# A change to a kernel

A Trainium2 kernel in raw Bass. Each change is traced through the code before it is run; then its result is given, and at the end why.

## The inputs

From the reference program:

~~~python
kernel_name = 'mk_flamingo_gated_d4_seqx_r8_a27d3c'
~~~

The reference program's inputs, by name, type and shape:

~~~text
x: float32 [32, 128, 128]
ctx_1024: float32 [32, 128, 128]
mask_BxSxS2_ff0: float32 [32, 128, 128]
mask_BxS2_ik0: int32 [32, 128]
g_xattn: float32 [4]
g_ffn: float32 [4]
L0_xattn_wq: float32 [128, 128]
L0_xattn_bq: float32 [128]
L0_xattn_wk: float32 [128, 128]
L0_xattn_bk: float32 [128]
L0_xattn_wv: float32 [128, 128]
L0_xattn_bv: float32 [128]
L0_xattn_wo: float32 [128, 128]
L0_xattn_bo: float32 [128]
L0_ffn_w1: float32 [512, 128]
L0_ffn_w2: float32 [128, 512]
L1_ffn_w_gate: float32 [512, 128]
L1_ffn_w_up: float32 [512, 128]
L1_ffn_w_down: float32 [128, 512]
L2_xattn_w_q: float32 [128, 128]
L2_xattn_w_kv: float32 [128, 16]
L2_xattn_w_concat: float32 [128, 128]
L2_ffn_switch_w: float32 [128, 8]
L2_ffn_switch_b: float32 [8]
L2_ffn_w1: float32 [8, 128, 512]
L2_ffn_b1: float32 [8, 512]
L2_ffn_w2: float32 [8, 512, 128]
L2_ffn_b2: float32 [8, 128]
L3_xattn_WQ: float32 [128, 128]
L3_xattn_WK: float32 [128, 128]
L3_xattn_WV: float32 [128, 128]
L3_xattn_WO: float32 [128, 128]
L3_ffn_W_exp: float32 [128, 512]
L3_ffn_b_exp: float32 [512]
L3_ffn_up_weights: float32 [9, 256, 2, 2]
L3_ffn_up_bias: float32 [512]
L3_ffn_down_weights: float32 [9, 256, 2, 2]
L3_ffn_W_con: float32 [512, 128]
L3_ffn_b_con: float32 [128]
L3_ffn_down_bias: float32 [128]
~~~

## The kernel

This version passes the check below. Parts that the changes do not touch are left out, as marked.

~~~python
from contextlib import ExitStack
import concourse.bass as bass
from concourse import mybir
ALU = mybir.AluOpType
ACT = mybir.ActivationFunctionType
AX = mybir.AxisListType
F32 = mybir.dt.float32
BF16 = mybir.dt.bfloat16
F16 = mybir.dt.float16
I32 = mybir.dt.int32
P = 128
NT = 32
# ... lines 13 to 17 left out
NQ = NT // QT
NP = NT // 2
HID = 512
NC = HID // P
NE = 8
# ... lines 23 to 29 left out
PART_ROWS = (NE + 1) * REGION
# ... lines 31 to 45 left out
LAST_PHASE = "F3"
ORDER = ["L0", "F0", "L1", "F1", "L2", "F2", "L3", "F3"]
def gated_layers(nc, A, out, q_scratch, v_scratch, o_scratch, slot_in, slot_out):
    phases = ORDER[:ORDER.index(LAST_PHASE) + 1]
    ctx = ExitStack()
    with ctx:
# ... lines 52 to 101 left out
        switch_w = sb("switch_w", [P, NE])
        switch_b = sb("switch_b", [P, NE])
# ... lines 104 to 124 left out
        con_nat = early[:, 0:HID].rearrange("p (n d) -> p n d", d=P)
        moe_w2 = sb("moe_w2", [P, NE, NC, P])
        con_bias = sb("con_bias", [P, 2, P])
# ... lines 128 to 130 left out
        up_row = sb("up_row", [1, HID])
        w_down = sb("w_down", [P, NC, P])
        quant_src = [bf_up[:, i // 2, i % 2, :] for i in range(4)] + [w_down[:, :, :].rearrange("p c d -> p (c d)")]
# ... lines 134 to 198 left out
        gate = sb("gate", [P, NT])
# ... lines 200 to 217 left out
        def shared_name(name):
            phase, _, signal = name.partition("_")
            if phase in ("a", "L1", "F3") and signal in ("xn", "xt", "xe"):
                return "tile_" + signal, {"a": 0, "L1": NQ, "F3": NQ + NT}[phase]
# ... lines 222 to 227 left out
            if name in ("a_qp", "F3_hp"):
                return "tile_proj", (phase == "F3") * 2 * NQ
            if phase in ("F0", "F1"):
                return "bit_" + signal, (phase == "F1" and signal != "hm") * NT
            return name, 0
        def S(name):
            name = shared_name(name)[0]
            if name not in s:
                s[name] = sem(name)
            return s[name]
# ... lines 238 to 244 left out
        def live(u, n=NT):
            return not isinstance(u, int) or 0 <= u < n
        def each_tile(eng, body, lead=1, tail=1, n=NT, loop_from=LOOP_FROM):
            for t in range(-lead, loop_from):
                body(t, t % 2)
            loop_to = n - max(2, 2 * ((lead + 1) // 2))
            with eng.Fori(loop_from, loop_to - 1, 2) as i:
                body(i, 0)
                body(i + 1, 1)
            for t in range(loop_to, n + tail):
                body(t, t % 2)
        def tile_of(buf, t):
            return buf[:, bass.ds(t * P, P)]
        def column(buf, t):
# ... lines 259 to 265 stand in the diff
        NORMS = {"F0": 0, "L1": NT, "F1": 2 * NT, "L2": 3 * NT, "L3": 4 * NT, "F3": 5 * NT}
        SIZES_FROM, SCALES_IN, QUANTISED_FROM = 9, 15, 17
        CON_AT, DOWN_FROM = 9, 12
        TENSOR_BETWEEN = {12: range(-X_LEAD, -5), 13: (-5,), 14: (-4, -3)}
        SCALAR_BETWEEN = {11: range(-X_LEAD, -6), 12: (-6, -5), 13: (-4, -3)}
        R_XT, R_HOT, R_RANK, R_ROW = 7, 10, 11, 12
        ROUTE_BEFORE = {-2: NT + 2, 5: NT + 3, 6: NT + 4, 7: NT + 5, 8: NT + 6, 9: NT + 7, 11: NT + 8}
        SECOND_TABLE_FROM, TRANSPOSED_AT, MASKS_FROM = 12, 13, 16
        RETURN_FROM = 30
        LAST_HEAD = {NS - 10: range(-X_LEAD, -6), NS - 6: (-6,), NS - 5: (-5,), NS - 4: (-4,), NS - 3: (-3,)}
        def first_of(quad_no):
            return quad_no % (NQ // PARTS) == 0
        def slots_before(part, i):
# ... lines 279 to 283 left out
        def iterations(layer):
            return range(-1 - PROJECT if layer == "L0" else -X_LEAD, NT + (R_ROW - QT + 1 if layer == "L2" else ATT[layer]["lag"]))
        def quad_done(t, after):
            return (t - after) // QT if (t - after) % QT == 0 and 0 <= (t - after) // QT < NQ else None
# ... lines 288 to 292 left out
        def xt_bank(layer, u):
            return bank[5 if layer == "F0" and u < 3 else 6]
        def bit_pairs(layer):
            return NP if layer == "F1" else 0
# ... lines 297 to 301 left out
        def _(sp):
            tok = "b s d -> s b d"
            def layer0_weight(i, name):
                sp.dma_start(l0_nat[:, i, :], A[name]).then_inc(S("w_l0"), 16)
            def chunk_load(c):
                first, last = CHUNKS[c]
                b, columns = slice(QT * first, QT * last), slice(QT * first * P, QT * last * P)
                sp.dma_start(x[:, columns].rearrange("p (b d) -> p b d", d=P),
                             A["x"][b].rearrange(tok)).then_inc(S(f"chunk_in{c}"), 16)
                if c == 0:
                    layer0_weight(2, "L0_xattn_wv")
                    layer0_weight(1, "L0_xattn_wk")
                    layer0_weight(3, "L0_xattn_wo")
                sp.dma_start(context[:, columns].rearrange("p (b d) -> p b d", d=P),
                             A["ctx_1024"][b].rearrange(tok)).then_inc(S(f"ctx_in_o_back{c}"), 16)
            layer0_weight(0, "L0_xattn_wq")
            for c in range(4):
# ... lines 319 to 334 stand in the diff
                                 A["L2_xattn_w_kv"][:, i * DH:(i + 1) * DH].unsqueeze(1).broadcast_to([P, NH, DH])
                                 ).then_inc(S("w_att"), 16)
                sp.dma_start(l2_wo[:, :], A["L2_xattn_w_concat"]).then_inc(S("w_att"), 16)
                sp.dma_start(l3_wq[:, :], A["L3_xattn_WQ"]).then_inc(S("w_att"), 16)
                sp.dma_start(l3_wkv[:, 0, :], A["L3_xattn_WK"]).then_inc(S("w_att"), 16)
                sp.dma_start(l3_wkv[:, 1, :], A["L3_xattn_WV"]).then_inc(S("w_att"), 16)
# ... lines 341 to 351 stand in the diff
                    u = t - 2
                    if live(u):
                        wait(sp, "t_on", u + 1)
                        sp.dma_start(o_scratch[u].rearrange("h i d -> i h d"),
                                     o_tok[:, u % 2, :].rearrange("i (h d) -> i h d", d=DH)
                                     ).then_inc(S(f"L0_oo{u % 2}"), 16)
                    u = t - 3
                    if live(u):
                        wait(sp, f"L0_oo{u % 2}", 16 * (u // 2 + 1))
                        past(sp, "t_ot", u - 3)
                        sp.dma_start(o_back[:, u % 4, :], o_scratch[u].rearrange("h (r c) d -> (h r) (c d)", r=8)
                                     ).then_inc(S(f"ctx_in_o_back{u % 4}"), 16)
                    c = quad(t, 8)
# ... lines 365 to 368 left out
                    if c is not None:
                        past(sp, "t_xt", c - 1)
                        sp.wait_ge(S(f"q_out_slot_in{c % 2}"), 16 * (c // 2 + 1))
# ... lines 372 to 375 left out
                    if c is not None:
                        past(sp, "t_pv", 2 * (QT * c - QT))
                        sp.wait_ge(S(f"st_v{c % 2}"), 16 * (c // 2 + 1))
                        sp.dma_start(vals[:, c % 2 * QT:c % 2 * QT + QT, :, 0:DH].rearrange("k j h d -> k (j h) d"),
                                     v_scratch[QT * c:QT * c + QT].rearrange("u h i d -> i (u h) d")
                                     ).then_inc(S(f"L0_v{c % 2}"), 16)
                    c = t + PROJECT
                    if live(c, NQ):
                        rows = slice(QT * c, QT * c + QT)
                        for n, (scratch, stage, name) in enumerate(((q_scratch, stage_q, "q_out_slot_in"),
                                                                    (v_scratch, stage_v, "st_v"))):
                            sp.wait_ge(S("a_qv"), 2 * c + n + 1)
                            past(sp, f"{name}{c % 2}", 16 * (c // 2))
# ... lines 389 to 397 stand in the diff
            sp.wait_ge(S("wq_ready"), 5)
            sp.dma_start(bf_up[:, 0, 0, :], A["L3_ffn_W_exp"]).then_inc(S("w_f3"), 16)
# ... lines 400 to 405 stand in the diff
                for first, last, of in ((0, NE, slice(0, NE)), (NE, NE + 1, slice(NE - 1, NE))):
                    table = expert_w[first:last]
                    sp.dma_start(table[:, :, 0:HID], A["L2_ffn_w1"][of]).then_inc(S("w_table"), 16)
                    sp.dma_start(table[:, :, HID + NC:HID + BW],
                                 A["L2_ffn_b2"][of].unsqueeze(1).broadcast_to([last - first, P, P])
                                 ).then_inc(S("w_table"), 16)
                    for e in range(first, last):
                        sp.dma_start(expert_w[e, :, HID:HID + NC],
                                     A["L2_ffn_b1"][min(e, NE - 1)].rearrange("(c p) -> p c", p=P),
                                     allow_slow_non_contiguous=True).then_inc(S("w_table"), 16)
                sp.wait_ge(S("zero_set"), 1)
                n = ROWS // P // NE
                for i in range(NE):
                    sp.dma_start(expert_rows[i * n * P:(i + 1) * n * P, :].rearrange("(r p) d -> p r d", p=P),
                                 over_blocks(zeros[:, :], n)).then_inc(S("zeroed"), 16)
            if "L2" in phases:
                sp.wait_ge(S("L1_pv"), NT)
            if "F2" in phases:
# ... lines 424 to 433 left out
                for s_no in range(NS):
# ... lines 435 to 443 left out
                    sp.wait_ge(S(f"q_out_slot_in{s_no % 2}"), 16 * (NQ // 2 + s_no // 2))
                    part = s_no // NS_PART
                    row = sp.value_load(row_int[0:1, s_no:s_no + 1], min_val=part * PART_ROWS,
                                        max_val=(part + 1) * PART_ROWS - P)
                    sp.dma_start(slot_x[:, s_no % RING, :], expert_rows[bass.ds(row, P), :]
                                 ).then_inc(S(f"q_out_slot_in{s_no % 2}"), 16)
                    past(sp, "G_yo", s_no - WEIGHT_RING + 1)
                    past(sp, f"w1_in{s_no % 2}", 16 * (s_no // 2))
                    sp.dma_start(weight_ring[:, s_no % WEIGHT_RING, :],
                                 expert_w[bass.ds(row // REGION - part * (NE + 1), 1)].rearrange("e d f -> (e d) f")
                                 ).then_inc(S(f"w1_in{s_no % 2}"), 16)
                returned_rows(1)
            done = {"L0": "L0_res", "F0": "F0_res", "L1": "L1_res", "F1": "F1_res", "L2": "L2_res",
                    "F2": "B_res", "L3": "L3_res", "F3": "F3_res"}[LAST_PHASE]
            before = 0
            if LAST_PHASE in ("L0", "L2", "L3"):
                done, before = "t_res", NT * ATT[LAST_PHASE]["number"]
# ... lines 461 to 469 left out
        def _(pool):
# ... lines 471 to 535 left out
            pool.wait_ge(S("a_xn"), NQ)
# ... lines 537 to 539 left out
            def butterfly_weights(n):
                src = A["L3_ffn_down_weights"][STAGES - 1 - n] if n < STAGES else A["L3_ffn_up_weights"][n - STAGES]
                pool.dma_start(bf_w[:, n % 2, :],
                               src.rearrange("k i j -> (k i j)").unsqueeze(0).broadcast_to([P, 1024])
                               ).then_inc(S(f"bf_in{n % 2}"), 16)
            def butterfly_step(k):
# ... lines 546 to 562 left out
                if i < 4:
                    c = i if up else (0, 2, 1, 3)[i]
                    weight = wv[:, c].unsqueeze(1).broadcast_to([P, 2, HID // 2 // w_n, w_n]) if up else wv[:, c]
# ... lines 566 to 584 left out
                pool.tensor_copy(rows[:, :, 1, :], left).then_inc(S("t_na"), 1)
                pool.wait_ge(S("t_na"), done + 3)
                pool.tensor_tensor(rows[:, :, 2, :], left, rows[:, :, 1, :], ALU.subtract).then_inc(S("t_na"), 1)
            n_butterfly = 0
            def butterfly_steps(n, last_stage):
                nonlocal n_butterfly
                for _ in range(n):
                    if n_butterfly < 6 * last_stage:
                        butterfly_step(n_butterfly)
                        n_butterfly += 1
            def down_begins():
                for i in range(2):
                    pool.wait_ge(S(f"q_out_slot_in{i}"), 16 * NQ // 2)
# ... lines 598 to 604 stand in the diff
                butterfly_weights(STAGES)
                butterfly_weights(STAGES + 1)
            def beside_last_attention():
                for v in range(NT):
                    split_maxima(2 * NT, v)
                    if v == 7:
                        norms(6 * NT, 16, 24, keep_scale=True)
                    elif v == 12:
                        norms(6 * NT, 24, NT, keep_scale=True)
                    elif v == 18:
                        norms(7 * NT, 0, 8)
                    elif v > 8:
                        butterfly_steps(3, 2 * STAGES)
                norms(7 * NT, 8, 24)
                norms(7 * NT, 24, NT)
            def quantised_weight(i, operation):
                own, inverse = quant_src[i], quant_inv[:, i:i + 1]
                if i == 0:
                    pool.wait_ge(S("wscale"), 1)
                if operation == 0:
                    link(pool.tensor_scalar(own, own, inverse, MAGIC, ALU.mult, ALU.add))
                elif operation == 1:
                    link(pool.tensor_scalar(own, own, -MAGIC, 1.0, ALU.add, ALU.mult))
# ... lines 628 to 635 stand in the diff
                    pool.wait_ge(S("con_T"), 1)
                if v >= DOWN_FROM:
                    butterfly_steps(3, STAGES)
                if 0 <= v - QUANTISED_FROM < 15:
                    quantised_weight(*divmod(v - QUANTISED_FROM, 3))
            for first, last in ((0, 8), (8, 24), (24, NT)):
                norms(NT, first, last)
            def rounded_F1(stats_before):
                pairs, steps = bit_pairs("F1"), NP + 2
                for j in range(-4, NP):
                    u, v = j + 4, j + 2
                    inv = small[:, j % 2, 8:12]
                    if live(u, NP) or live(v, NP):
                        pool.wait_ge(S("bit_inv"), steps + j + 5)
                    if live(u, NP):
# ... lines 651 to 656 left out
                    if j >= 3 and j % 4 == 3 and j < NP - 1:
# ... lines 658 to 672 left out
            if "F2" in phases:
# ... lines 674 to 680 left out
                def rows_of_quad(c):
                    pool.wait_ge(S("R_cnt"), c + 1)
                    first = starts_0[:, c // (NQ // PARTS), :] if first_of(c) else starts[:, QT, :]
# ... lines 684 to 688 left out
                    if first_of(c + 1):
                        link(pool.tensor_copy(ends[:, c // (NQ // PARTS), :], starts[:, QT, :]))
# ... lines 691 to 703 left out
                for c in range(NQ):
                    norm_of_quad(c)
                    if 1 <= c < NQ - 1:
                        rows_of_quad(c - 1)
                        scatter(c - 1)
                for s_no in range(NS):
# ... lines 710 to 714 left out
                    if s_no == 3:
                        rows_of_quad(NQ - 2)
                    elif s_no == 5:
                        scatter(NQ - 2)
                    elif s_no == 7:
                        rows_of_quad(NQ - 1)
                    elif s_no == 9:
                        scatter(NQ - 1)
# ... lines 723 to 739 left out
        def _(act):
            def row(name):
                return A[name].unsqueeze(0).broadcast_to([P, A[name].shape[0]])
            act.dma_start(gates[:, 0:4], row("g_xattn")).then_inc(S("gates_in"), 16)
            act.dma_start(gates[:, 4:8], row("g_ffn")).then_inc(S("gates_in"), 16)
            act.dma_start(bq_row[:, :], row("L0_xattn_bq")).then_inc(S("bias_in"), 16)
            act.dma_start(bv_row[:, :], row("L0_xattn_bv")).then_inc(S("bias_in"), 16)
            act.dma_start(bo_row[:, :], row("L0_xattn_bo")).then_inc(S("bias_in"), 16)
            act.dma_start(bk_row[:, :], row("L0_xattn_bk")).then_inc(S("bias_in"), 16)
            act.wait_ge(S("gates_in"), 32)
            act.activation(tgate[:, :], gates[:, :], ACT.Tanh).then_inc(S("tgate"), 1)
            def project(c):
                n = c + 1
                if live(n, NQ):
# ... lines 754 to 760 left out
                if live(c, NQ):
# ... lines 762 to 764 left out
                    if c < NQ // 2:
                        act.activation(contextT[:, QT * P * c:QT * P * (c + 1)], bank[2 + c % 2], ACT.Copy
                                       ).then_inc(S("a_ctxT"), 1)
            def attention(layer):
                number, own, lag = ATT[layer]["number"], layer != "L0", ATT[layer]["lag"]
                tiles, quads = number * NT, number * NQ
                own_quads = quads - NQ
                if not own:
                    act.wait_ge(S("one_head"), 1)
                def quad_bank(c):
                    return bank[2] if layer == "L2" and c == 0 else bank[5]
# ... lines 776 to 794 left out
                def iteration(t):
# ... lines 796 to 826 left out
                    u, w = t - lag, t - R_XT
                    if layer == "L2" and live(w):
# ... lines 829 to 833 left out
                    if layer == "L2" and live(w):
# ... lines 835 to 864 left out
            def bit_ffn(layer, gated, steps, next_iteration=None):
                pairs = bit_pairs(layer)
                for j in steps:
                    u = j + 3
                    if live(u, NP):
                        for r in range(2):
                            act.wait_ge(S("bit_hp"), 2 * (pairs + u) + r + 1)
                            if gated:
                                past(act, "bit_hm", 2 * (u - 1) + r + 1)
                                g = act.activation(bit_gate[:, r, :], bank[2 * r], ACT.Silu,
                                                   scale=small[:, u % 2, 12 + r:13 + r])
                            else:
                                past(act, "bit_ht", pairs + u - 1)
                                g = act.activation(bit_hid[:, 2 * (u % 2) + r, :], bank[2 * (u % 2) + r], ACT.Gelu,
                                                   scale=small[:, u % 2, 12 + r:13 + r])
                            g.then_inc(S("bit_ge"), 1)
                    u = j + 5
                    if live(u, NP):
                        past(act, "bit_qx", pairs + u - 1)
                        act.wait_ge(S("norms"), NORMS[layer] + 2 * u + 2)
                        for n in (2 * u, 2 * u + 1):
                            m = act.activation(xn_quad[:, n % 4, :], tile_of(x, n), ACT.Identity,
                                               bias=shift[:, n:n + 1], scale=rstd[:, n:n + 1])
                        m.then_inc(S("bit_xn"), 1)
                    u = j + 4
                    if live(u, NP):
                        act.wait_ge(S("bit_xt"), pairs + u + 1)
                        past(act, "bit_hp", 2 * (pairs + u - 1))
                        act.activation(xqT_bf[:, u % 2, :], xt_bank(layer, u).bitcast(F16)[:, 0:2 * P], ACT.Copy,
                                       bias=-HALF_ZERO).then_inc(S("bit_xe"), 1)
                    v = j + 2
                    if live(v, NP):
                        act.wait_ge(S("bit_ht"), pairs + v + 1)
                        past(act, "bit_yp", pairs + v - 1)
                        act.activation(bit_hidT[:, v % 2, :], bank[4 + v % 2].bitcast(F16)[:, 0:2 * HID], ACT.Copy,
                                       bias=-HALF_ZERO).then_inc(S("bit_he"), 1)
                    if next_iteration is not None and j in SCALAR_BETWEEN:
                        if j == min(SCALAR_BETWEEN):
                            act.wait_ge(S("bit_qx"), 2 * NP)
                        for t in SCALAR_BETWEEN[j]:
                            next_iteration(t)
# ... lines 906 to 913 stand in the diff
                        wait(act, "L1_xt", t + 4)
                        wait(act, "L1_sp", t + 2)
                        act.activation(xnT[:, 1 - p, :], bank[1 - p][:, 0:P], ACT.Copy).then_inc(S("L1_xe"), 1)
                    if live(t + 1):
                        wait(act, "L1_nm", t + 2)
                        wait(act, "L1_tp", t)
                        wait(act, "L1_r", 2 * t)
                        act.activation(hid2[:, 1 - p, 0:P], hid[:, 1 - p, 0:P], ACT.Exp,
                                       bias=small[:, 1 - p, 0:1],
                                       accum_out=small[:, 1 - p, 1:2]).then_inc(S("L1_ex"), 1)
                    if live(t):
                        wait(act, "L1_tp", t + 1)
                        wait(act, "L1_pv", t - 1)
                        act.activation(oT[:, p, :], bank[4 + p][:, 0:P], ACT.Copy).then_inc(S("L1_te"), 1)
                each_tile(act, l1, lead=3)
            if "F1" in phases:
                iteration = attention("L2")
                bit_ffn("F1", True, range(-5, NP), iteration)
            if "L2" in phases:
                for t in range(-2, NT + 2):
                    iteration(t)
            if "F2" in phases:
                last_iteration = attention("L3")
                def routing_weights(part):
                    at = slice(part * NT_PART, (part + 1) * NT_PART)
                    act.wait_ge(S("R_hot"), (part + 1) * NQ // PARTS)
# ... lines 940 to 960 left out
            if "L3" in phases:
# ... lines 962 to 965 left out
            if "F3" in phases:
# ... lines 967 to 982 left out
        def _(pe):
# ... lines 984 to 991 left out
            def project(c):
                n = c + 1
                if live(n, NQ):
# ... lines 995 to 1003 left out
                if live(c, NQ):
# ... lines 1005 to 1013 left out
                        m = pe.matmul(bank[7][:, j * P:(j + 1) * P], tile_of(contextT, QT * c + j),
                                      l0_T[:, 2, :], start=True, stop=True)
                    m.then_inc(S("a_qp"), 1)
                if c == 0:
                    for j in range(QT):
                        m = pe.matmul(bank[6][:, j * P:(j + 1) * P], tile_of(contextT, j), l0_T[:, 1, :],
                                      start=True, stop=True)
                    m.then_inc(S("t_kp"), 1)
            def attention(layer):
                number, own = ATT[layer]["number"], layer != "L0"
                lag, masked = ATT[layer]["lag"], layer == "L3"
                tiles, quads = number * NT, number * NQ
                own_tiles, own_quads = tiles - NT, quads - NQ
                pe.wait_ge(S("pool_set"), SET_VALS)
                pe.wait_ge(S("fut"), 5)
                if own:
                    pe.wait_ge(S("w_att"), 16 * 8)
                def quad_bank(c):
                    return bank[2] if layer == "L2" and c == 0 else bank[5]
                wq, wk, wv, wo = {
                    "L0": (None, l0_T[:, 1, :], None, l0_T[:, 3, :]),
                    "L2": (l2_wq[:, :], l2_wkv[:, 0, :], l2_wkv[:, 1, :], l2_wo[:, :]),
                    "L3": (l3_wq[:, :], l3_wkv[:, 0, :], l3_wkv[:, 1, :], l3_wo[:, :])}[layer]
                def group(buf, u, g):
                    at = slice(u % QT * P, u % QT * P + P)
                    rows = slice(HR * g, HR * g + HR)
                    return buf[rows, u // QT % 2, at] if len(buf.shape) == 3 else buf[rows, u // QT % 2, :, at]
                def pair_of_scores(u, g, v, f):
                    if live(u):
                        pe.wait_ge(S("t_q23"), 2 * (quads + u // QT + 1))
                        pe.wait_ge(S("t_q01"), 2 * (quads + u // QT + 1))
                        past(pe, "t_ex", 2 * (tiles + u) + g)
                    if live(v):
# ... lines 1047 to 1101 left out
                def iteration(t):
                    u, w = t - lag, t - R_XT
                    routed = layer == "L2" and live(w)
                    if layer == "L2" and t == -6:
                        pe.wait_ge(S("bit_ge"), 2 * 2 * NP)
                    if layer == "L2" and t == -3:
                        pe.wait_ge(S("bit_hm"), 2 * NP)
                    if layer == "L2" and t == 0:
# ... lines 1110 to 1114 left out
                    if not own and t == -2:
                        pe.wait_ge(S("a_qv"), 2 * NQ)
# ... lines 1117 to 1121 left out
                    if layer == "L2":
# ... lines 1123 to 1128 left out
                            pe.wait_ge(S(f"ctx_in_o_back{u % 4}"), 16 * (u // 4 + 2))
                        past(pe, "t_oe", tiles + u)
                        pe.transpose(bank[7][:, 0:P], o_tok[:, u % 2, :] if own else o_back[:, u % 4, :], ident[:, :]
                                     ).then_inc(S("t_ot"), 1)
                    if routed:
                        pe.wait_ge(S("R_xn"), w + 1)
                        past(pe, "t_oe", done(u))
                        pe.transpose(bank[7][:, 2 * P:3 * P], ring[:, w % ROUTE_RING, 0:P], ident[:, :]).then_inc(S("R_xt"), 1)
                    if live(t + 1):
                        pe.wait_ge(S("t_na"), 4 * (tiles + t + 2))
                        past(pe, "t_nm", tiles + t + 1)
                        past(pe, "t_on", done(t - 1))
                        past(pe, "t_res", done(u))
# ... lines 1142 to 1148 stand in the diff
                        m.then_inc(S("wT"), 1)
                    if not own and t == CON_AT + 1:
                        pe.wait_ge(S("con_T"), 1)
                    c = quad(t, 6)
                    if c is not None:
                        if own:
                            pe.wait_ge(S("t_xn"), own_tiles + QT * (c + 1))
                            past(pe, "t_ve", own_quads + c)
                        else:
                            pe.wait_ge(S(f"L0_q{c % 2}"), 16 * (c // 2 + 1))
                        past(pe, "t_kn", quads + c)
                        for j in range(QT):
                            m = pe.transpose(quad_bank(c)[:, j * P:(j + 1) * P],
# ... lines 1162 to 1183 left out
                        pe.wait_ge(S("t_oe"), tiles + u + 1)
# ... lines 1185 to 1196 left out
                    if routed:
                        pe.wait_ge(S("R_xe"), w + 1)
                        past(pe, "t_oe", done(u + 1))
                        pe.matmul(bank[7][:, P:P + NE], xnT[:, w % 2, :], switch_w[:, :], start=True, stop=True
                                  ).then_inc(S("R_lp"), 1)
                    c = quad_done(t, R_RANK)
                    if layer == "L2" and c is not None:
# ... lines 1204 to 1213 left out
                    if own and c is not None:
# ... lines 1215 to 1219 left out
                        if layer == "L2" and c == 0:
# ... lines 1221 to 1224 left out
            def quantised_weights(layer, gated):
                for i in (0, 1, 2):
                    if i == 1 and not gated:
                        continue
                    n = {("F0", 0): 1, ("F0", 2): 2, ("F1", 0): 3, ("F1", 1): 4, ("F1", 2): 5}[layer, i]
# ... lines 1230 to 1236 left out
            def bit_ffn(layer, gated, steps, next_iteration=None):
                pairs = bit_pairs(layer)
                for j in steps:
                    u = j + 3
                    if live(u, NP):
# ... lines 1242 to 1253 left out
                    if live(v, NP):
# ... lines 1255 to 1263 left out
                    if live(u, NP):
# ... lines 1265 to 1271 left out
                    if live(v, NP):
                        pe.wait_ge(S("bit_hq"), pairs + v + 1)
                        past(pe, "bit_he", pairs + v - 1)
                        for r in range(2):
                            for c in range(NC):
                                at = r * HID + c * P
                                m = pe.transpose(bank[4 + v % 2].bitcast(F16)[:, at:at + P],
                                                 low_halves(bit_hid[:, 2 * (v % 2) + r, c * P:(c + 1) * P]),
                                                 ident_half[:, :])
                        m.then_inc(S("bit_ht"), 1)
                    if next_iteration is not None and j in TENSOR_BETWEEN:
                        for t in TENSOR_BETWEEN[j]:
                            next_iteration(t)
# ... lines 1285 to 1295 stand in the diff
                        wait(pe, "L1_xn", t + 4)
                        wait(pe, "L1_xe", t + 2)
                        pe.transpose(bank[1 - p][:, 0:P], xn[:, 1 - p, :], ident[:, :]).then_inc(S("L1_xt"), 1)
                    if live(t + 2):
                        wait(pe, "L1_xe", t + 3)
                        wait(pe, "L1_sm", t + 1)
                        pe.matmul(bank[2 + p][:, 0:P], xnT[:, p, :], tile_of(contextT, t + 2), start=True,
                                  stop=True).then_inc(S("L1_sp"), 1)
                    if live(t):
                        wait(pe, "L1_ex", t + 1)
                        wait(pe, "L1_te", t - 1)
                        pe.transpose(bank[4 + p][:, 0:P], hid2[:, p, 0:P], ident[:, :]).then_inc(S("L1_tp"), 1)
                    if live(t - 1):
                        wait(pe, "L1_te", t)
                        wait(pe, "L1_res", t - 2)
                        pe.matmul(bank[7 - p][:, 0:P], oT[:, 1 - p, :], tile_of(context, t - 1), start=True,
                                  stop=True).then_inc(S("L1_pv"), 1)
                each_tile(pe, l1, lead=3)
            if "F1" in phases:
                pe.wait_ge(S("L1_res"), NT)
                quantised_weights("F1", True)
                iteration = attention("L2")
                bit_ffn("F1", True, range(-4, NP), iteration)
            if "L2" in phases:
                for t in range(-2, NT + 2):
                    iteration(t)
            if "F2" in phases:
                last_iteration = attention("L3")
                pe.wait_ge(S("t_ve"), NQ)
                pe.wait_ge(S("w_moe"), 16 * 2)
                w2 = moe_w2[:, :, :, :].rearrange("f e c d -> f (e c d)")
                expert = {}
                def load_expert(t):
                    if t == NS_PART:
                        pe.wait_ge(S("R_slots"), 2)
                    if 0 <= t < NS:
                        expert[t] = pe.value_load(expert_int[0:1, t:t + 1], min_val=0, max_val=NE - 1)
                def last_weights():
                    pe.wait_ge(S("mask_f"), 1)
                    pe.wait_ge(S("R_cnt"), NQ)
                    for i in range(1 + HG):
                        m = pe.transpose(bank[7][:, i * NT:(i + 1) * NT], mask_f[:, i * P:(i + 1) * P],
                                         ident[0:NT, 0:NT])
                    m.then_inc(S("wT"), 1)
                pe.wait_ge(S("w_exp"), 16)
                pe.wait_ge(S("R_slots"), 1)
                pe.wait_ge(S("t_mx"), 2 * 2 * NT)
                pe.wait_ge(S("t_ex"), 2 * 2 * NT)
                for t in range(-2, NS + 1):
# ... lines 1345 to 1352 left out
                    if live(t + 2, NS):
                        pe.wait_ge(S(f"q_out_slot_in{t % 2}"), 16 * (NQ // 2 + (t + 2) // 2 + 1))
# ... lines 1355 to 1379 left out
            if "L3" in phases:
                for t in range(-2, iterations("L3").stop):
                    last_iteration(t)
            if "F3" in phases:
# ... lines 1384 to 1390 left out
                pe.wait_ge(S("up_row"), 1)
                for c in range(NC):
                    m = pe.matmul(bank[1][:, c:c + 1], up_row[0:1, c * P:(c + 1) * P], ones[0:1, 0:1],
# ... lines 1394 to 1419 left out
        def _(dve):
# ... lines 1421 to 1463 left out
            def project(c):
# ... lines 1465 to 1467 left out
                if live(c, NQ):
                    if c >= NQ // 2:
# ... lines 1470 to 1483 left out
            def attention(layer):
                number, own = ATT[layer]["number"], layer != "L0"
                lag, gate = ATT[layer]["lag"], ATT[layer]["gate"]
                tiles, quads = number * NT, number * NQ
# ... lines 1488 to 1501 left out
                def iteration(t):
                    u, v, w = t - lag, t + 2, t - R_XT
# ... lines 1504 to 1518 left out
                    if live(t + 1):
                        dve.wait_ge(S("t_mt"), tiles + t + 2)
                        past(dve, "t_s2", 2 * (tiles + t))
                        dve.tensor_tensor(nmax_one[:, (t + 1) % 2, :, :], over_blocks(bank[6][:, 3 * P:4 * P].bitcast(BF16)[:, 0:P], HG),
                                          max_row[:, :].unsqueeze(2).broadcast_to([P, HG, P]), ALU.mult
# ... lines 1524 to 1552 left out
                    if live(t - 1):
# ... lines 1554 to 1558 left out
                        dve.tensor_tensor(o_tok[:, (t - 1) % 2, :].rearrange("q (h d) -> q h d", d=DH), sums[:, :, 0:DH],
                                          o_inv[:, :].unsqueeze(2).broadcast_to([P, NH, DH]), ALU.mult
# ... lines 1561 to 1564 left out
                    if live(u):
# ... lines 1566 to 1568 left out
                        dve.scalar_tensor_tensor(out=tile_of(x, u), in0=bank[6][:, 2 * P:3 * P],
                                                 scalar=tgate[:, gate:gate + 1], in1=tile_of(x, u),
                                                 op0=ALU.mult, op1=ALU.add).then_inc(S("t_res"), 1)
                    c = quad_done(t, R_RANK) if layer == "L2" else None
# ... lines 1573 to 1577 left out
                    if layer == "L2" and live(w):
                        dve.wait_ge(S("R_lp"), w + 1)
                        dve.tensor_tensor(logits[:, w // QT % 2, w % QT, :], bank[7][:, P:P + NE], switch_b[:, :], ALU.add
# ... lines 1581 to 1585 left out
                    if layer == "L2" and c is not None:
                        hot_experts(c)
                    if layer == "L2" and t == NT + 2:
                        mask_rows()
                    c = quad_done(t, R_ROW)
                    if layer == "L2" and c is not None:
# ... lines 1592 to 1597 left out
                    if not own and 0 <= i < 5:
                        dve.wait_ge(S("w_quant"), 16 * 5)
                        link(dve.tensor_reduce(quant_sum[:, i:i + 1], quant_src[i], AX.X, ALU.add,
# ... lines 1601 to 1604 left out
            def mask_rows():
# ... lines 1606 to 1608 left out
                dve.tensor_copy(mask_f[:, P:(1 + HG) * P].rearrange("t (b n j) -> t b n j", b=HG, j=HR),
                                mask_f[:, 0:P].rearrange("t (b j) -> t b j", j=HR).unsqueeze(2)
                                .broadcast_to([NT, HG, HG, HR])).then_inc(S("mask_f"), 1)
            def hot_experts(c):
                own, of_quad = logits[:, c % 2, :, :], off_max[:, QT * c:QT * c + QT, :]
                most = quad_m.unsqueeze(2).broadcast_to([P, QT, NE])
# ... lines 1615 to 1623 left out
            def quantised_weights(gated, gate):
# ... lines 1625 to 1629 left out
                for col, i in enumerate((first, first, down, down, other)):
                    if i == down:
                        link(dve.tensor_scalar(ffn_sw[:, col:col + 1], quant_scale[:, i:i + 1], tgate[:, gate:gate + 1],
# ... lines 1633 to 1635 left out
            def bit_ffn(layer, gated, steps):
                pairs = bit_pairs(layer)
                for j in steps:
                    u, v = j + 4, j + 2
                    a, b = live(u, NP), live(v, NP)
# ... lines 1641 to 1646 left out
                    if live(j, NP):
# ... lines 1648 to 1666 left out
                    if live(j, NP):
# ... lines 1668 to 1673 left out
                    if live(j, NP):
# ... lines 1675 to 1690 left out
                            m = dve.tensor_scalar(xq[:, n, :], xn_quad[:, n, :], inv[:, r:r + 1], TO_HALF, ALU.mult,
                                                  ALU.add)
                        m.then_inc(S("bit_qx"), 1)
                    if b:
                        for r in range(2):
                            n = 2 * (v % 2) + r
                            m = dve.tensor_scalar(bit_hid[:, n, :], bit_hid[:, n, :], inv[:, 2 + r:3 + r], TO_HALF,
                                                  ALU.mult, ALU.add)
                        m.then_inc(S("bit_hq"), 1)
            def first_steps(t):
                if "F0" in phases:
                    if t == NT:
                        quantised_weights(False, 4)
# ... lines 1704 to 1711 stand in the diff
            if "L1" in phases:
                def l1(t, p):
                    if live(t + 2):
                        wait(dve, "L1_sp", t + 3)
                        wait(dve, "L1_ex", t + 1)
                        dve.scalar_tensor_tensor(out=hid[:, p, 0:P], in0=bank[2 + p][:, 0:P], scalar=L1_SCALE,
                                                 in1=tile_of(add_mask, t + 2), op0=ALU.mult,
                                                 op1=ALU.add).then_inc(S("L1_sm"), 1)
                    if live(t):
                        wait(dve, "L1_ex", t + 1)
                        dve.reciprocal(small[:, p, 2:3], small[:, p, 1:2]).then_inc(S("L1_r"), 1)
                    if live(t + 2):
                        wait(dve, "L1_sm", t + 3)
# ... lines 1725 to 1741 left out
            if "F1" in phases:
                quantised_weights(True, 5)
                bit_ffn("F1", True, range(-4, NP))
            if "L2" in phases:
                iteration = attention("L2")
                for t in range(iterations("L2").start, NT + 2):
                    iteration(t)
            if "F2" in phases:
                def slot_table(part, step):
                    of_part = slice(part * NS_PART, (part + 1) * NS_PART)
                    local = slot_no[0:1, 0:NS_PART]
                    if step == 0:
                        dve.wait_ge(S("R_start"), (part + 1) * NQ // PARTS)
# ... lines 1755 to 1769 left out
                    elif step == 2:
                        link(dve.tensor_tensor(slot_of, local.unsqueeze(2).broadcast_to([1, NS_PART, NE - 1]),
# ... lines 1772 to 1780 left out
                def gates_of(part):
# ... lines 1782 to 1785 left out
                    link(dve.tensor_scalar(gate[:, at], route_m[:, 1, at], tgate[:, 6:7], None, ALU.mult))
                    dve.sem_inc(S("R_gate"), 1)
                def last_masks(step):
# ... lines 1789 to 1805 left out
                    else:
                        first, last = KEEP_FROM[step - 3:step - 1]
                        n = last - first
                        link(dve.tensor_tensor(keep_home[step - 3][:, 0:n], ident_blocks[:, :].unsqueeze(1).unsqueeze(1)
                                               .broadcast_to([P, n, HG, HR]),
                                               keep_all[:, 1:1 + HG, first:last].rearrange("p b t -> p t b").unsqueeze(3)
# ... lines 1812 to 1814 left out
                def add_returned(first, last):
                    part = first // NT_PART
                    for t in range(first, last):
# ... lines 1818 to 1820 left out
                        dve.scalar_tensor_tensor(out=x[:, t * P:(t + 1) * P], in0=returned[part][:, at:at + P],
                                                 scalar=gate[:, t:t + 1], in1=x[:, t * P:(t + 1) * P],
# ... lines 1823 to 1849 left out
            if "L3" in phases:
# ... lines 1851 to 1859 left out
            if "F3" in phases:
                dve.wait_ge(S("bf_step"), 12 * STAGES)
                link(dve.tensor_tensor(up_row[:, :], up_row[:, :], bf_up[0:1, STAGES % 2, 1, :], ALU.add))
                dve.sem_inc(S("up_row"), 1)
                link(dve.tensor_tensor(con_bias[:, 0, :], con_bias[:, 0, :], con_bias[:, 1, :], ALU.add))
                link(dve.tensor_scalar(con_bias[:, 0, :], con_bias[:, 0, :], tgate[:, 7:8], None, ALU.mult))
# ... lines 1866 to 1870 left out
                def f3(t, p):
# ... lines 1872 to 1876 left out
                    if live(t):
                        dve.tensor_tensor(tile_of(x, t), tile_of(x, t), con_bias[:, 0, :],
# ... lines 1879 to 1902 left out
~~~

## The check

Each version is built for the chip and then run in the instruction-level simulator with its race detector on. The run must end, and the outputs must be finite and agree with the reference within bounds. A version can fail by a data race, a semaphore race, a deadlock, NaN or inf, wrong values, a read of memory that it has not written, or a refusal by the build. The simulator fills memory that was never written with NaN and refuses most reads of bytes that still belong to an earlier tile.

## Change 1, to the kernel above

~~~diff
--- before.py
+++ after.py
@@ -259,7 +259,7 @@
             return buf[:, bass.ds(t, 1)]
         def over_blocks(ap, n):
             return ap.unsqueeze(1).broadcast_to([ap.shape[0], n, ap.shape[1]])
-        ATT = {"L0": dict(number=0, gate=0, lag=4), "L2": dict(number=1, gate=2, lag=2),
+        ATT = {"L0": dict(number=0, gate=0, lag=5), "L2": dict(number=1, gate=2, lag=2),
                "L3": dict(number=2, gate=3, lag=2)}
         SPLIT_BY_POOL = ("L0", "L3")
         X_LEAD = 10
@@ -319,16 +319,7 @@
                 chunk_load(c)
             def row(name):
                 return A[name].unsqueeze(0).broadcast_to([P, A[name].shape[0]])
-            def quantised_layers_weight(i):
-                name = ("L0_ffn_w1", "L0_ffn_w2", "L1_ffn_w_gate", "L1_ffn_w_up", "L1_ffn_w_down")[i]
-                if i in (1, 4):
-                    sp.dma_start(quant_src[i], A[name]).then_inc(S("w_quant"), 16)
-                else:
-                    sp.dma_start(quant_src[i].rearrange("p (c d) -> p c d", d=P),
-                                 A[name].rearrange("(c p) d -> p c d", p=P)).then_inc(S("w_quant"), 16)
             def later_weights():
-                for n in range(2):
-                    sp.wait_ge(S(f"q_out_slot_in{n}"), 16 * NQ // 2)
                 sp.dma_start(l2_wq[:, :], A["L2_xattn_w_q"]).then_inc(S("w_att"), 16)
                 for i in range(2):
                     sp.dma_start(l2_wkv[:, i, :].rearrange("p (h d) -> p h d", d=DH),
@@ -341,11 +332,9 @@
                 sp.dma_start(l3_wo[:, :], A["L3_xattn_WO"]).then_inc(S("w_att"), 16)
                 sp.dma_start(switch_w[:, :], A["L2_ffn_switch_w"]).then_inc(S("w_moe"), 16)
                 sp.dma_start(switch_b[:, :], row("L2_ffn_switch_b")).then_inc(S("w_moe"), 16)
-                sp.dma_start(con_bias[:, 0, :], row("L3_ffn_b_con")).then_inc(S("w_con"), 16)
-                sp.dma_start(con_bias[:, 1, :], row("L3_ffn_down_bias")).then_inc(S("w_con"), 16)
-                sp.dma_start(up_row[:, :], A["L3_ffn_up_bias"].unsqueeze(0)).then_inc(S("w_con"), 16)
-                sp.dma_start(con_nat[:, :, :], A["L3_ffn_W_con"].rearrange("(c p) d -> p c d", p=P)
-                             ).then_inc(S("w_con"), 16)
+                sp.dma_start(con_bias[:, 0, :], row("L3_ffn_b_con")).then_inc(S("w_f3"), 16)
+                sp.dma_start(con_bias[:, 1, :], row("L3_ffn_down_bias")).then_inc(S("w_f3"), 16)
+                sp.dma_start(up_row[:, :], A["L3_ffn_up_bias"].unsqueeze(0)).then_inc(S("w_f3"), 16)
                 sp.dma_start(mask_nat[:, :], A["mask_BxS2_ik0"]).then_inc(S("keep_in"), 16)
             def l0_rows():
                 for t in iterations("L0"):
@@ -389,9 +378,8 @@
                             sp.dma_start(scratch[rows].rearrange("u h (r c) d -> (h r) u (c d)", r=8),
                                          stage[:, rows, :]).then_inc(S(f"{name}{c % 2}"), 16)
                     if t == 1:
-                        later_weights()
-                    if 3 <= t < 8:
-                        quantised_layers_weight(t - 3)
+                        sp.dma_start(con_nat[:, :, :], A["L3_ffn_W_con"].rearrange("(c p) d -> p c d", p=P)
+                                     ).then_inc(S("w_con"), 16)
             sp.wait_ge(S("pool_set"), SET_VALS)
             l0_rows()
             sp.wait_ge(S("t_s1"), 2 * NT)
@@ -400,6 +388,7 @@
             sp.dma_start(bf_up[:, 0, 1, :], row("L3_ffn_b_exp")).then_inc(S("w_f3"), 16)
             sp.dma_start(add_mask[:, :].rearrange("p (b d) -> p b d", d=P),
                          A["mask_BxSxS2_ff0"].rearrange(tok)).then_inc(S("mask_in"), 16)
+            later_weights()
             sp.dma_start(moe_w2[:, :, :, :].rearrange("p e c d -> p (e c) d"),
                          A["L2_ffn_w2"].rearrange("e (c p) d -> p (e c) d", p=P)).then_inc(S("w_exp"), 16)
             if "F2" in phases:
@@ -598,7 +587,7 @@
                 butterfly_weights(0)
                 butterfly_weights(1)
             def up_begins():
-                pool.wait_ge(S("w_f3"), 16 * 2)
+                pool.wait_ge(S("w_f3"), 16 * 5)
                 pool.wait_ge(S("R_slots"), PARTS)
                 for c in range(4):
                     pool.wait_ge(S(f"scattered_{c}"), 16 * QT * PARTS)
@@ -628,8 +617,17 @@
                 else:
                     pool.tensor_scalar(quant_bf0[:, i, :] if i < 2 else quant_bf[:, i - 2, :], own, 1.0, -1.0,
                                        ALU.min, ALU.max).then_inc(S("wq_ready"), 1)
+            def quantised_layers_weight(i):
+                name = ("L0_ffn_w1", "L0_ffn_w2", "L1_ffn_w_gate", "L1_ffn_w_up", "L1_ffn_w_down")[i]
+                if i in (1, 4):
+                    pool.dma_start(quant_src[i], A[name]).then_inc(S("w_quant"), 16)
+                else:
+                    pool.dma_start(quant_src[i].rearrange("p (c d) -> p c d", d=P),
+                                 A[name].rearrange("(c p) d -> p c d", p=P)).then_inc(S("w_quant"), 16)
             for v in range(NT):
                 split_maxima(0, v)
+                if 1 <= v < 6:
+                    quantised_layers_weight(v - 1)
                 if v == DOWN_FROM - 4:
                     down_begins()
                 if v == DOWN_FROM:
@@ -906,8 +904,8 @@
             iteration = attention("L0")
             for t in iterations("L0"):
                 iteration(t)
-                if "F0" in phases and t > NT - 1:
-                    bit_ffn("F0", False, range(t - NT - 5, t - NT - 4) if t < NT + 3 else range(-2, NP))
+                if "F0" in phases and t > NT:
+                    bit_ffn("F0", False, range(t - NT - 6, t - NT - 5) if t < NT + 4 else range(-2, NP))
             if "L1" in phases:
                 def l1(t, p):
                     if live(t + 3):
@@ -1142,7 +1140,7 @@
                         pe.transpose(bank[6][:, 3 * P:4 * P].bitcast(BF16)[:, 0:P], nmax_parts[:, (t + 1) % 2, :],
                                      ident_bf[:, :]).then_inc(S("t_mt"), 1)
                     if not own and t == CON_AT:
-                        pe.wait_ge(S("w_con"), 64)
+                        pe.wait_ge(S("w_con"), 16)
                         pe.wait_ge(S("t_kn"), quads + (t + 4) // QT + 1)
                         for i in range(NC):
                             m = pe.transpose(bank[5][:, i * P:(i + 1) * P], con_nat[:, i, :], ident[:, :])
@@ -1285,11 +1283,11 @@
             iteration = attention("L0")
             for t in iterations("L0"):
                 iteration(t)
-                if "F0" in phases and t == NT:
+                if "F0" in phases and t == NT + 1:
                     pe.wait_ge(S("t_mx"), 2 * NT)
                     quantised_weights("F0", False)
-                if "F0" in phases and t > NT - 1:
-                    bit_ffn("F0", False, range(t - NT - 4, t - NT - 3) if t < NT + 3 else range(-1, NP))
+                if "F0" in phases and t > NT:
+                    bit_ffn("F0", False, range(t - NT - 5, t - NT - 4) if t < NT + 4 else range(-1, NP))
             if "L1" in phases:
                 def l1(t, p):
                     if live(t + 3):
@@ -1704,8 +1702,8 @@
                     bit_ffn("F0", False, range(t - NT - 4, t - NT - 3))
             iteration = attention("L0")
             for t in iterations("L0"):
-                if t > NT:
-                    first_steps(t - 1)
+                if t > NT + 1:
+                    first_steps(t - 2)
                 iteration(t)
             if "F0" in phases:
                 bit_ffn("F0", False, range(-1, NP))
~~~

### Trace

**Step 1. The hunks, in diff order.**
- `ATT["L0"]` lag 4 → 5. This moves every L0 `u = t - lag` and the end of `iterations("L0")`.
- SP `quantised_layers_weight` is removed from SP. `later_weights` loses its two waits on `q_out_slot_in{n}`.
- `con_bias` (two halves) and `up_row` now signal `w_f3`. The `con_nat` load leaves `later_weights`.
- Under `if t == 1:` SP issues only the `con_nat` load, which signals `w_con`. The loads at t = 3..7 are gone.
- `later_weights()` is called after the `add_mask` load.
- `up_begins` waits `w_f3` for 16*5 instead of 16*2.
- Pool issues the five weight DMAs at v = 1..5, signalling `w_quant`.
- ACT, PE and DVE start F0 one L0 iteration later.
- PE's `w_con` wait goes 64 → 16.

**Step 2. Loop bounds with lag 5.**
L0 iterations end at NT + lag, so the last t goes from NT+3 = 35 to NT+4 = 36. The last residual tile is u = 36 - 5 = 31, so all 32 tiles are covered.

ACT F0 before: t=32,33,34 gave j=-5,-4,-3, and t=35 gave range(-2,16). After: t=33 gives 33-32-6 = -5, t=34 gives -4, t=35 gives -3. At t=36, `t < NT + 4` is false, so range(-2,16) runs. Every j from -5 to 15 runs once.

PE: t=33 gives -4, t=34 gives -3, t=35 gives -2, and t=36 gives range(-1,16). `quantised_weights("F0", False)` runs at t=33, before the first step. Nothing is skipped.

DVE: t=34 calls `first_steps(32)`, which does the quantised weights and j=-4. t=35 gives -3, t=36 gives -2, then `range(-1, NP)` follows. The sequence is complete and keeps its place one iteration after PE.

**Step 3. Does the longer lag break the o_back ring or close a cycle?**
SP at t loads `o_back[:, u % 4, :]` for u = t-3 behind `past(sp, "t_ot", u - 3)`, so tile u-4 must have been transposed. PE now transposes tile n at iteration n+5. SP at t needs tile t-7, which PE does at iteration t-2.

PE at t-2 reads tile t-7, loaded by SP at t-4. No later SP row is needed for it. Four slots hold tiles t-3..t-6 while t-7 is released, so the ring still fits.

The PE wait `16 * (u // 4 + 2)` depends on u alone. For u=0 it is 32: one context chunk plus one o_back load. For u=31 it is 144: one chunk plus eight loads. The counts agree.

**Step 4. PSUM at the L0/F0 seam.**
The L0 residual reads `bank[6][:, 2*P:3*P]` for u, and F0 takes `xt_bank` = bank 5 for u < 3 and bank 6 from u = 3. PE's bit step j handles u = j+3 or j+4 in left-out lines.

Relative to the residual tile, F0 stands where it stood: before, t=32 paired L0 tile 28 with PE j=-4, and now t=33 pairs 28 with -4. Work fixed to t, such as scores and `t_mt`, is one iteration further behind. `past(pe, "t_res", done(u))` moves with u as well. The shift keeps the spacing or widens it.

**Step 5. Semaphore totals.**
`w_f3`: `W_exp`, `b_exp`, `con_bias` 0, `con_bias` 1 and `up_row` make five, so 80 is reached. The wait asks for the full total, so no subset of DMAs can meet it.

`w_con` has one DMA, 16. `w_att` has l2_wq, two kv, l2_wo, l3_wq, two kv and l3_wo: eight, matching `16 * 8`. `w_quant` still has five, and DVE waits `16 * 5`. Other waiters on `w_f3` or `w_con` in left-out lines cannot be seen.

**Step 6. Who orders con_bias and up_row before DVE reads them?**
DVE in F3 waits `bf_step` at `12 * STAGES`. Pool's up half of those steps follows `up_begins`, which waited `w_f3` for 80. The reads of `up_row` and `con_bias` are therefore ordered transitively.

**Step 7. Can the late later_weights deadlock?**
SP reaches it after `t_s1` 2*NT and `wq_ready` 5. `wq_ready` comes from Pool's quantising, v = 17..31, which needs `w_quant` (now Pool's own DMAs at v = 1..5) and DVE's scales. None of these needs `w_att`, `w_moe` or `keep_in` on a printed line.

PE asks for `w_att` in `attention("L2")`, after L1. L1 needs the mask, which is issued ahead of `later_weights`. `mask_rows` runs at L2 t = NT+2. No cycle appears.

**Step 8. Pool's new DMAs.**
They are plain same-type copies from the Pool queue into SBUF. The Trainium skill's DMA bandwidth and descriptors page lets GpSimd issue such copies. DVE takes the sizes only after all five landed. Pool reads `own` at v ≥ 17, with `wscale` waited at i == 0, which follows DVE's waited reductions. That closes the landing.

**Step 9. What did the removed q_out waits protect?**
They asked for 16*NQ//2 = 64 on each semaphore, meaning all eight `stage_q` stores had landed. At c = 6 and 7 the `past` calls ask for only 48, so the last two stores may still be in flight at t = 1.

If `bf_up` shared bytes with `stage_q`, there would be a race. `down_begins` keeps the same wait for the butterfly buffers, so something there does reuse that space. The definitions of `early`, `bf_up` and `stage_q` are left out.

The gated list also held l2/l3 weights and `mask_nat`, which now follow `t_s1` 2*NT. By then all query loads, each behind its q_out wait (c = 6 and 7 ask for 64), are done. The protection may have been for those alone. No printed line shows an overlap with the ungated loads.

**Step 10. Weighing.**
Loop bounds, counts and transitive orders all close. The riskiest new access is the ungated load of `con_nat` at t = 1, with the Pool loads into `bf_up` at v = 1..4 and into `w_down` at v = 5. Their landing is closed by `w_con` 16 and `w_quant` 80, while any earlier tenants would lie in left-out lines. The forecast is a pass, with a data race there as the main alternative.

Verdict before the run: it passes the check (chance of passing: 62 in 100).

### Result

The version failed with a data race.

~~~text
RaceCondition: Single-core race (core 0)
READ(switch_w) without proper synchronization with prior op WRITE(switch_w) that updates w_moe to 16, but this READ only waited on w_moe >= 0. The prior op is SDMA packets on HWDGE queue of SP (qSPDynamicHW) engines 0,1,2,3,4,5,6,7,8,9,10,11,12,13,14,15 (#120 on engine 0).
Prior Instruction I-323 :  SP DMACopy out=[dt.float32@switch_w_set:[[8, 128], [1, 8]]] in=[dt.float32@in_L2_ffn_switch_w_dram_set:[[8, 128], [1, 8]]] queue=qSPDynamicHW mode=Copy oob_is_err=True cce_op=AluOpType.bypass single_packet=False ant_dge_precooked=True  update:S[w_moe]+=16
Current Instruction I-10872 :  PE Matmult wait:S[t_oe]>=38 out=[dt.float32@bank67_set+640:[[1024, 128], [1, 8]]] in=[dt.float32@switch_w_set:[[8, 128], [1, 8]], dt.float32@xnT_set:[[256, 128], [1, 128]]] start_tensor_calc=True stop_tensor_calc=True tile_size=(128, 128) tile_position=(0, 0)  update:S[R_lp]++1
~~~

## Trying a fix

The message names the SP load of `switch_w`, which raises `w_moe` to 16, and PE's router matmul into `R_lp`, which waited on `w_moe >= 0`. That matmul runs in `attention("L2")`; the printed PE wait on `w_moe`, for 32, comes only in F2. Before the change PE waited for `w_con` at 64, and the fourth of those loads, `con_nat`, followed `switch_w` and `switch_b` on the SP queue, so its completion likely covered both. The change moved `con_nat` to `t == 1`, ahead of `later_weights()`, and cut the wait to 16. `w_att` at 64 covers only loads issued before `switch_w`. A repair can have PE wait for both `w_moe` loads before the first router matmul. The L2 attention preamble does this once, and DVE's read of `switch_b` inherits it through `R_lp`.

~~~diff
--- before.py
+++ after.py
@@ -1027,4 +1027,5 @@
                 if own:
                     pe.wait_ge(S("w_att"), 16 * 8)
+                    pe.wait_ge(S("w_moe"), 16 * 2)
                 def quad_bank(c):
                     return bank[2] if layer == "L2" and c == 0 else bank[5]
~~~

Two DMAs raise `w_moe`, so 32 is the full total and neither can be missed. SP issues both without waiting on anything in L2, so the added wait should close no cycle. It precedes every router matmul, and DVE reads `switch_b` only behind `R_lp`. The remaining risk is another read, such as one of `mask_nat`, `con_bias` or `up_row` in left-out lines, that also leaned on the old order and was hidden by this stop. Chance of passing: 80 in 100.

The patched version passed the check.

The run confirms that two loads on `w_moe` and a PE wait for 32 close the reported race; the patched version was not run on a chip. The patch cures the fault and keeps the change. The try's "`w_att` at 64" misstates the number: PE waits for `w_att` at `16 * 8`, which is 128. All eight of those loads are issued before `switch_w`, so the wait still does not cover it. `if own:` holds for L3 too, so the new wait is emitted again there. PE's F1 steps now follow both loads, and the later F2 wait is redundant.

## Why change 1 failed

The rule, from the code: each operand loaded by an SP DMA needs, before every reader, a wait that cannot pass until it has landed. The old cover was indirect: by the Trainium skill's DMA page, each engine's increment lands only after that engine's earlier writes. The loads of `switch_w`, `switch_b` and `con_nat` each span 128 partitions and so use all 16 engines. The old wait for 64 needed the increments of `con_nat` on all of them, and so the two earlier loads as well.

On a chip nothing orders the pair either, so stale weights are permitted, though the distance makes them unlikely (not run).

The trace in hindsight. Step 5 fell short: its counts are right, but "`w_con` has one DMA, 16" matches producers to thresholds and never asks what the old 64 had ordered besides its own loads. It left `w_moe` out. Step 7 named `w_moe` only as a possible deadlock, and step 9's list of formerly gated loads omitted `switch_w` and `switch_b`. Step 10's claim that "transitive orders all close" therefore did not hold.

The printed code had it all: the reader `pe.matmul(bank[7][:, P:P + NE], xnT[:, w % 2, :], switch_w[:, :]` stands in the iteration body that L2 runs, and `pe.wait_ge(S("w_moe"), 16 * 2)` after the L2 loop. Searching for each moved load's first reader would have shown this.

The recounts in steps 2, 3 and 5 hold. The alternative in steps 9 and 10, old tenants under `con_nat` or `bf_up`, was not the fault: the patched version keeps those loads where this change put them.

To carry over. When a DMA is moved, or a wait on a later DMA on the same engines is moved or lowered, take that DMA and each load issued before it, find its first reader on each engine, and name the wait that covers it. A wait on another semaphore may have been the only cover, through strongly ordered increments on the same queue and the same engines.
